# A change to a kernel

A Trainium2 kernel in Tile for eight cores. Each change is traced through the code before it is run; then its result is given, and at the end why.

## The inputs

From the reference program:

~~~python
kernel_name = 'mk_adaln_d1_jaxref_r8_888ff4'
~~~

The reference program's inputs, by name, type and shape, before any split over the cores:

~~~text
L0_attn_x: bfloat16 [1, 2048, 256]
L0_attn_rms_w: bfloat16 [256]
L0_attn_wq: bfloat16 [256, 256]
L0_attn_wk: bfloat16 [256, 64]
L0_attn_wv: bfloat16 [256, 64]
L0_attn_wo: bfloat16 [256, 256]
L0_ffn_gate_weight: bfloat16 [16, 256]
L0_ffn_e_score_correction_bias: bfloat16 [16]
L0_ffn_gate_w: bfloat16 [16, 128, 256]
L0_ffn_up_w: bfloat16 [16, 128, 256]
L0_ffn_down_w: bfloat16 [16, 256, 128]
L0_ffn_sh_gate_w: bfloat16 [256, 256]
L0_ffn_sh_up_w: bfloat16 [256, 256]
L0_ffn_sh_down_w: bfloat16 [256, 256]
L0_c: bfloat16 [1, 256]
L0_wmod: bfloat16 [256, 1536]
~~~

## The kernel

This version passes the check below.

~~~python
import ml_dtypes
import numpy as np
import concourse.bass as bass
from concourse import mybir
from concourse.libnrt import PhysicalAddress, get_dma_mask_from_physical
A = mybir.AluOpType
F = mybir.ActivationFunctionType
X = mybir.AxisListType.X
BF = mybir.dt.bfloat16
F32 = mybir.dt.float32
HF = mybir.dt.float16
AX8 = ("core_a", "core_b", "hbm")
NEG = -1e30
CFG = {'acp': ['V', 'V'], 'x2c': ['V', 'V'], 'dg': ['V', 'V'], 'h': ['V', 'V'], 'r2': ['A', 'P'], 'wdir': [(0, 3), (1, 1), (1, 3)], 'wpool': [(0, 3), (1, 5)]}
LAST = 0
ORDER = """
max:0 xid:0 red:0:2 xid:1 vaug red:0:3 red:0:1 score:0 gate red:0:0 sub:0:2 natdg sub:0:1 exp:0:2 spin:21
spin:10 spin:14 exp:0:1 sub:0:3 spin:22 sub:0:0 exp:0:3 max:1 exp:0:0 gab red:1:2 spin:17 pack gbc red:1:3
spin:18 pv:0:1 packc red:1:0 pv:0:0 woG pv:0:2 pv:0:3 red:1:1 score:1 recip:0 at:0 sub:1:3 trigB sub:1:2
exp:1:3 atr:0 sub:1:1 acp:0 exp:1:2 sub:1:0 waitA aout:0 shw exp:1:1 spin:0 pv:1:2 bn:0 spin:1 exp:1:0 aggr:0
pv:1:1 x2c:0 pv:1:3 r2:0 dsh pv:1:0 spin:6 recip:1 table dg:0 spin:5 at:1 z2:0 h2:0:0 atr:1 spin:23 acp:1
h2:0:1 aout:1 waitB gu:0:3 bn:1 gu:0:2 aggr:1 silu:0:3 vadd:1 x2c:1 r2:1 logits:0 gu:0:4 silu:0:2 act:0:3
tanh:0 uc:0:2 gu:0:7 dg:1 rsc:0 R:0:0 silu:0:4 R:0:1 act:0:2 R:0:2 z2:1 R:0:3 uc:0:4 gu:0:8 R:0:4 h2:1:0
silu:0:7 act:0:4 R:0:5 gu:0:6 h2:1:1 silu:0:8 R:0:6 act:0:7 gu:0:1 silu:0:6 act:0:8 logits:1 uc:0:6 gu:1:1
R:0:7 silu:0:1 R:0:8 act:0:6 tanh:1 R:0:9 gu:1:5 uc:0:1 R:1:0 R:0:10 silu:1:1 R:1:1 rsc:1 R:1:2 gu:1:4 R:0:11
R:1:3 act:0:1 silu:1:5 R:1:4 act:1:1 gu:1:7 act:1:5 silu:1:4 R:1:5 R:0:12 gu:1:8 uc:1:4 R:1:6 R:0:13 silu:1:7
R:1:7 act:1:4 wtr:0 R:1:8 gu:1:0 uc:1:7 wcp:0 R:1:9 silu:1:8 act:1:7 R:1:10 gu:1:2 silu:1:0 act:1:8 gu:1:3
R:1:11 act:1:0 silu:1:2 R:1:12 gu:1:6 uc:1:2 R:1:13 silu:1:3 act:1:2 wb:1:0 silu:1:6 act:1:3 wb:1:3 wbc:1:0
wb:1:1 wei:1:7 down:1:0 uc:1:6 wei:1:3 wb:1:2 down:1:7 act:1:6 wei:1:1 wbc:1:2 wei:1:2 down:1:3 wei:1:8
down:1:1 down:1:2 wei:1:4 wei:1:5 down:1:8 wei:1:6 down:1:4 down:1:6 down:1:5 gu:0:5 fin:1 wei:0:8 wei:0:3
flush gu:0:0 wei:0:6 silu:0:5 wei:0:1 wei:0:4 down:0:8 silu:0:0 wei:0:7 down:0:1 act:0:5 down:0:6 act:0:0
down:0:7 down:0:3 wei:0:5 wei:0:2 down:0:0 down:0:5 down:0:2 down:0:4 fin:0
"""
def input_shard_spec():
    return {
        "L0_ffn_gate_w": (AX8, None, None),
        "L0_ffn_up_w": (AX8, None, None),
        "L0_ffn_down_w": (AX8, None, None),
        "L0_ffn_sh_gate_w": (AX8, None),
        "L0_ffn_sh_up_w": (AX8, None),
        "L0_ffn_sh_down_w": (AX8, None),
    }
def _tables():
    d = np.arange(16)
    inv = 1.0 / 10000.0 ** (np.arange(0, 16, 2) / 16.0)
    sgn = np.where(d % 2 == 0, -1.0, 1.0)
    rope = np.zeros((8, 128, 896), np.float32)
    mask = np.zeros((8, 128, 288 + 512), np.float32)
    i = np.arange(32)[:, None]
    for c in range(8):
        pos = 256 * c - 64 + np.arange(320)
        ang = np.maximum(pos, 0)[None, :] * inv[d // 2][:, None]
        cos, sin = np.cos(ang), np.sin(ang) * sgn[:, None]
        q = np.concatenate([0.25 * cos[:, 64:], -0.25 * sin[:, 64:]], 0)
        rope[c, :, 0:256] = np.tile(q, (4, 1))
        rope[c, :, 256:576] = np.tile(cos, (8, 1))
        rope[c, :, 576:896] = np.tile(np.concatenate([sin, -sin], 0), (4, 1))
        jj = np.arange(96)[None, :]
        for v in range(3):
            ok = (jj >= i) & (jj <= i + 64)
            if c == 0 and v < 2:
                ok = ok & (jj >= 64 - 32 * v)
            mask[c, :, 96 * v : 96 * v + 96] = np.tile(np.where(ok, 0.0, NEG), (4, 1))
        j = np.arange(128)[None, :]
        for v in range(2):
            for t in range(2):
                qi = 32 * t + i
                ok = (j >= qi) & (j <= qi + 64)
                if c == 0 and v == 0:
                    ok = ok & (j >= 64)
                o = 288 + (v * 2 + t) * 128
                mask[c, :, o : o + 128] = np.tile(np.where(ok, 0.0, NEG), (4, 1))
    ident = np.eye(128, dtype=np.float32)
    onehot = np.tile(np.eye(32, dtype=np.float32), (4, 4))
    const = np.concatenate([ident, onehot], 1)
    b = ml_dtypes.bfloat16
    return rope.astype(np.float16), mask.astype(b), const.astype(b)
def kernel(tc, ins, outs):
    nc = tc.nc
    S, V, G, T, SP = nc.scalar, nc.vector, nc.gpsimd, nc.tensor, nc.sync
    x_d = ins["L0_attn_x"][0]
    out = outs[0]
    rope_np, mask_np, const_np = _tables()
    rope_d = nc.inline_tensor(rope_np, name="rope_t")
    mask_d = nc.inline_tensor(mask_np, name="mask_t")
    const_d = nc.inline_tensor(const_np, name="const_t")
    with (
        tc.sbuf_pool(name="sb", bufs=1) as sb,
        tc.sbuf_pool(name="wk", bufs=3) as wk,
        tc.psum_pool(name="ps", bufs=8) as ps,
        tc.tile_pool(name="dr", bufs=1, space=bass.MemoryType.DRAM) as dr,
    ):
        def bank(name, dt=F32):
            return ps.tile([128, 512 if dt == F32 else 1024], dt, name=name, tag="bk")
        def sbt(shape, dt, name):
            return sb.tile(shape, dt, name=name)
        warm = sbt([128, 512], BF, "warm")
        G.memset(warm[:], 0.0)
        epsln = sbt([128, 2], F32, "epsln")
        G.memset(epsln[:, 0:1], 1e-5)
        G.memset(epsln[:, 1:2], 1e-6)
        mhalf = sbt([128, 1], F32, "mhalf")
        G.memset(mhalf[:], -0.5)
        onesm = sbt([128, 128], BF, "onesm")
        G.memset(onesm[:], 1.0 / 256.0)
        xh = sbt([128, 256], BF, "xh")
        G.memset(xh[64:128, :], 0.0)
        gs8 = sbt([128, 2, 8], F32, "gs8")
        G.memset(gs8[:], NEG)
        vaug = sbt([128, 4, 4, 17], HF, "vaug")
        G.memset(vaug[:], 1.0)
        S.preload_act_table_set("natural_log_exp_and_others")
        pid = SP.partition_id()
        xt = sbt([128, 2, 256], BF, "xt")
        const = sbt([128, 256], BF, "const")
        crt = sbt([128, 2], BF, "crt")
        rmt = sbt([128, 2], BF, "rmt")
        gwn = sbt([32, 128], BF, "gwn")
        wmod = sbt([128, 2, 1536], BF, "wmod")
        wm_d = ins["L0_wmod"].rearrange("(c p) n -> p c n", p=128)
        natg = sbt([128, 2, 256], BF, "natg")
        natu = sbt([128, 2, 256], BF, "natu")
        natd = sbt([128, 2, 2, 128], BF, "natd")
        nats = sbt([96, 256], BF, "nats")
        wq = sbt([128, 2, 256], BF, "wq")
        wkb = sbt([128, 2, 64], BF, "wkb")
        wvb = sbt([128, 2, 64], BF, "wvb")
        wo = sbt([128, 2, 256], BF, "wo")
        rope = sbt([128, 896], HF, "rope")
        mask = sbt([128, 800], BF, "mask")
        biasb = sbt([128, 16], BF, "biasb")
        S.dma_start(out=wmod[:, :, 0:512], in_=wm_d[:, :, 0:512])
        S.dma_start(out=crt[:], in_=ins["L0_c"].rearrange("o (c p) -> p (o c)", p=128))
        S.dma_start(out=const[:], in_=const_d[:])
        SP.dma_start(out=xt[:], in_=x_d[bass.ds(pid * 256, 256), :].rearrange("(t p) f -> p t f", p=128))
        SP.dma_start(out=xh[0:64, :], in_=x_d[bass.ds(((pid + 7) % 8) * 256 + 192, 64), :])
        SP.dma_start(out=rmt[:], in_=ins["L0_attn_rms_w"].rearrange("(c p) -> p c", p=128))
        SP.dma_start(out=wkb[:], in_=ins["L0_attn_wk"].rearrange("(c p) n -> p c n", p=128))
        SP.dma_start(out=wq[:], in_=ins["L0_attn_wq"].rearrange("(c p) n -> p c n", p=128))
        SP.dma_start(out=rope[:], in_=rope_d[bass.ds(pid, 1)].rearrange("o p w -> (o p) w"))
        SP.dma_start(out=wvb[:], in_=ins["L0_attn_wv"].rearrange("(c p) n -> p c n", p=128))
        SP.dma_start(out=natg[:], in_=ins["L0_ffn_gate_w"].rearrange("n f h -> f n h"))
        SP.dma_start(out=natu[:], in_=ins["L0_ffn_up_w"].rearrange("n f h -> f n h"))
        SP.dma_start(out=wmod[:, :, 512:1536], in_=wm_d[:, :, 512:1536])
        SP.dma_start(out=mask[:], in_=mask_d[bass.ds(pid, 1)].rearrange("o p w -> (o p) w"))
        SP.dma_start(out=nats[0:32, :], in_=ins["L0_ffn_sh_gate_w"][:])
        SP.dma_start(out=nats[32:64, :], in_=ins["L0_ffn_sh_up_w"][:])
        SP.dma_start(out=nats[64:96, :], in_=ins["L0_ffn_sh_down_w"][:])
        SP.dma_start(out=natd[:], in_=ins["L0_ffn_down_w"].rearrange("n (c p) f -> p n c f", p=128))
        SP.dma_start(out=wo[:], in_=ins["L0_attn_wo"].rearrange("(c p) n -> p c n", p=128))
        SP.dma_start(out=gwn[:], in_=ins["L0_ffn_gate_weight"].rearrange("n (c p) -> (n c) p", p=128))
        SP.dma_start(
            out=biasb[:], in_=ins["L0_ffn_e_score_correction_bias"][:].partition_broadcast(128)
        )
        ident = const[:, 0:128]
        idh = sbt([128, 128], HF, "idh")
        onehot = const[:, 128:256]
        wpkA = sbt([128, 1216], BF, "wpkA")
        wpkB = sbt([128, 512], BF, "wpkB")
        wallA = sbt([128, 8, 1216], BF, "wallA")
        wallB = sbt([128, 8, 512], BF, "wallB")
        fin = [sbt([128, 256], BF, f"fin{t}") for t in range(2)]
        every = [sbt([128, 8, 256], BF, f"every{t}") for t in range(2)]
        with tc.collective(
            replica_groups=[list(range(8))],
            shared_outs=[wallA[:], wallB[:], every[0][:], every[1][:]],
            sems=4,
        ) as cc, tc.manual_schedule(
            engines={mybir.EngineType.PE, mybir.EngineType.Activation, mybir.EngineType.DVE, mybir.EngineType.Pool}
        ):
            wps = bank("wps")
            def spin(k, n=256):
                for _ in range(k):
                    T.matmul(wps[:, 0:n], lhsT=warm[:, 0:128], rhs=warm[:, 0:n], start=True, stop=True)
            spin(11)
            ec = sbt([128, 2], F32, "ec")
            cs = sbt([128, 2], HF, "cs")
            S.activation(out=ec[:], in_=crt[:], func=F.Exp, scale=-1.0)
            S.activation(out=ec[:], in_=ec[:], func=F.Ln, bias=1.0)
            S.activation(out=ec[:], in_=ec[:], func=F.Exp, scale=-1.0)
            for c in range(2):
                S.mul(cs[:, c : c + 1], crt[:, c : c + 1], ec[:, c : c + 1])
            modp = bank("modp")
            for k, j in enumerate((0, 1, 2, 3)):
                for c in range(2):
                    T.matmul(modp[:, k : k + 1], lhsT=wmod[:, c, j * 128 : j * 128 + 128], rhs=cs[:, c : c + 1], start=c == 0, stop=c == 1)
            spin(6)
            st = sbt([128, 3, 6], F32, "st")
            mv = sbt([128, 3, 2], F32, "mv")
            for k, src in enumerate((xt[:, 0, :], xt[:, 1, :], xh[:])):
                V.bn_stats(out=st[:, k, :], in_=src)
            for k in range(3):
                V.bn_aggr(out=mv[:, k, :], in_=st[:, k, :])
            rstd = sbt([128, 3], F32, "rstd")
            S.activation(out=rstd[:], in_=mv[:, :, 1], func=F.Ln, bias=epsln[:, 0:1])
            S.activation(out=rstd[:], in_=rstd[:], func=F.Exp, scale=-0.5)
            xc = sbt([128, 3, 256], HF, "xc")
            dg = sbt([128, 3, 128], HF, "dg")
            for k, src in enumerate((xt[:, 0, :], xt[:, 1, :], xh[:])):
                V.tensor_scalar(out=xc[:, k, :], in0=src, scalar1=mv[:, k, 0:1], scalar2=None, op0=A.subtract)
            for k in range(3):
                V.tensor_scalar(out=dg[:, k, :], in0=ident, scalar1=rstd[:, k : k + 1], scalar2=None, op0=A.mult)
            moda = sbt([128, 2, 2], F32, "moda")
            modr = sbt([128, 2, 2], F32, "modr")
            V.tensor_copy(out=moda[:, 0, :], in_=modp[:, 0:2])
            V.tensor_scalar(out=moda[:, 1, :], in0=modp[:, 2:4], scalar1=1.0, scalar2=None, op0=A.add)
            V.tensor_tensor(out=modr[:], in0=moda[:], in1=rmt[:].unsqueeze(1).broadcast_to([128, 2, 2]), op=A.mult)
            wqA = sbt([128, 4, 2, 4, 2, 16], HF, "wqA")
            wkA = sbt([128, 2, 2, 4, 2, 16], HF, "wkA")
            wks = wkb[:].rearrange("p c (g d) -> p (c g) d", g=4)
            wkd = wkA[:].rearrange("p a c g u d -> p a u (c g) d")
            for a in range(2):
                G.tensor_copy(out=wkd[:, a, a], in_=wks)
                for e in range(2):
                    G.tensor_copy(out=wkd[:, a, 1 - a, :, e::2], in_=wks[:, :, 1 - e :: 2])
            wqs = wq[:].rearrange("p c (g r d) -> p r (c g) d", g=4, r=4)
            wqd = wqA[:].rearrange("p r c g s d -> p s r (c g) d")
            G.tensor_copy(out=wqd[:, 0], in_=wqs)
            G.tensor_copy(out=idh[:], in_=ident)
            biasp = sbt([128, 16], F32, "biasp")
            G.tensor_scalar(out=biasp[:], in0=biasb[:], scalar1=0.5, scalar2=None, op0=A.add)
            zT = [bank(f"zT{c}") for c in range(2)]
            zS = [bank(f"zS{c}") for c in range(2)]
            for z, c in ((zT, 1), (zS, 0), (zT, 0), (zS, 1)):
                if True:
                    cc_ = slice(c * 128, c * 128 + 128)
                    T.matmul(z[c][:, 64:192], lhsT=xc[:, 0, cc_], rhs=dg[:, 0, :], start=True, stop=True)
                    T.matmul(z[c][:, 192:320], lhsT=xc[:, 1, cc_], rhs=dg[:, 1, :], start=True, stop=True)
                    T.matmul(z[c][:, 0:64], lhsT=xc[0:64, 2, cc_], rhs=dg[0:64, 2, 0:64], start=True, stop=True)
            hT = sbt([128, 2, 320], HF, "hT")
            sq = sbt([128, 2, 320], BF, "sq")
            for c in range(2):
                S.activation(out=sq[:, c, :], in_=zS[c][:, 0:320], func=F.Square, scale=moda[:, 1, c : c + 1], bias=moda[:, 0, c : c + 1])
                V.tensor_scalar(out=hT[:, 1 - c, :], in0=zT[1 - c][:, 0:320], scalar1=modr[:, 1, 1 - c : 2 - c], scalar2=modr[:, 0, 1 - c : 2 - c], op0=A.mult, op1=A.add)
            V.tensor_copy(out=wqd[:, 1], in_=wqs)
            kps = [bank("kA"), bank("kB")]
            qps = [bank("q0"), bank("q1")]
            msp = bank("msp")
            def kmm(s, c):
                T.matmul(kps[s][:, 0:320], lhsT=wkA[:, s, c].rearrange("p g u d -> p (g u d)"), rhs=hT[:, c, :], start=c == 1, stop=c == 0)
            def qmm(r):
                for c in range(2):
                    T.matmul(qps[r // 2][:, (r % 2) * 256 : (r % 2) * 256 + 256], lhsT=wqA[:, r, c].rearrange("p g s d -> p (g s d)"), rhs=hT[:, c, 64:320], start=c == 0, stop=c == 1)
            kmm(0, 1)
            kmm(1, 1)
            pw0 = bank("pw0", BF)
            for n in range(2):
                for c in range(2):
                    T.transpose(pw0[:, (n * 2 + c) * 128 : (n * 2 + c + 1) * 128], natg[:, n, c * 128 : c * 128 + 128], ident)
            kmm(0, 0)
            kmm(1, 0)
            for c in range(2):
                T.matmul(msp[:, 0:320], lhsT=onesm[:], rhs=sq[:, c, :], start=c == 0, stop=c == 1)
            for n in range(2):
                for c in range(2):
                    o = 512 + (n * 2 + c) * 128
                    T.transpose(pw0[:, o : o + 128], natu[:, n, c * 128 : c * 128 + 128], ident)
            qmm(2)
            qmm(3)
            qmm(0)
            qmm(1)
            modq = bank("modq")
            for k in range(8):
                for c in range(2):
                    T.matmul(modq[:, k : k + 1], lhsT=wmod[:, c, (4 + k) * 128 : (5 + k) * 128], rhs=cs[:, c : c + 1], start=c == 0, stop=c == 1)
            vps = bank("vp")
            for b in range(4):
                for c in range(2):
                    T.matmul(vps[:, 256 + b : 257 + b], lhsT=sq[:, c, 64 * b : 64 * b + 128], rhs=onesm[:, 0:1], start=c == 0, stop=c == 1)
            for b in range(4):
                for c in range(2):
                    T.matmul(vps[:, b * 64 : b * 64 + 64], lhsT=hT[:, c, 64 * b : 64 * b + 128], rhs=wvb[:, c, :], start=c == 0, stop=c == 1)
            lnms = sbt([128, 320], F32, "lnms")
            rs2 = sbt([128, 320], HF, "rs2")
            S.activation(out=lnms[:], in_=msp[:, 0:320], func=F.Ln, bias=epsln[:, 1:2])
            S.activation(out=rs2[:], in_=lnms[:], func=F.Exp, scale=-0.5)
            q1s = sbt([128, 512], HF, "q1s")
            S.copy(out=q1s[:], in_=qps[1][:])
            modb = sbt([128, 8], F32, "modb")
            S.copy(out=modb[:], in_=modq[:, 0:8])
            S.copy(out=wpkA[:, 0:1024], in_=pw0[:, 0:1024])
            rs2c = sbt([128, 4], F32, "rs2c")
            S.activation(out=rs2c[:], in_=vps[:, 256:260], func=F.Ln, bias=epsln[:, 1:2])
            S.activation(out=rs2c[:], in_=rs2c[:], func=F.Exp, scale=-0.5)
            k1 = sbt([128, 320], HF, "k1")
            k2 = sbt([128, 320], HF, "k2")
            khat = sbt([128, 320], HF, "khat")
            V.tensor_tensor(out=k1[:], in0=kps[0][:, 0:320], in1=rope[:, 256:576], op=A.mult)
            V.tensor_tensor(out=k2[:], in0=kps[1][:, 0:320], in1=rope[:, 576:896], op=A.mult)
            V.tensor_tensor(out=k1[:], in0=k1[:], in1=k2[:], op=A.add)
            qtab = sbt([128, 256], HF, "qtab")
            V.tensor_tensor(out=qtab[:], in0=rope[:, 0:256], in1=rs2[:, 64:320], op=A.mult)
            V.tensor_tensor(out=khat[:], in0=k1[:], in1=rs2[:], op=A.mult)
            qhat = sbt([128, 8, 4, 32], HF, "qhat")
            def op_qh(t):
                cs_ = slice(4 * t, 4 * t + 4)
                for h, srcq in ((0, qps[0]), (1, q1s)):
                    V.tensor_tensor(
                        out=qhat[:, cs_, 2 * h : 2 * h + 2, :].rearrange("p c r q -> p r c q"),
                        in0=srcq[:].rearrange("p (r c q) -> p r c q", r=2, c=8)[:, :, cs_],
                        in1=qtab[:].rearrange("p (c q) -> p c q", c=8)[:, cs_].unsqueeze(1).broadcast_to([128, 2, 4, 32]),
                        op=A.mult,
                    )
            def op_vaug():
                V.tensor_tensor(
                    out=vaug[:, :, :, 0:16], in0=vps[:, 0:256].rearrange("p (b g d) -> p b g d", b=4, g=4),
                    in1=rs2c[:].unsqueeze(2).unsqueeze(3).broadcast_to([128, 4, 4, 16]), op=A.mult,
                )
            op_qh(0)
            op_qh(1)
            modc = modb[:].rearrange("p (a b) -> p a b", a=4)[:, 0::3]
            cbp = sbt([128, 2], F32, "cbp")
            gs = sbt([128, 2, 2], F32, "gs")
            gm = sbt([128, 2, 2], F32, "gm")
            gcol = sbt([128, 2, 2], F32, "gcol")
            gch = sbt([128, 2, 2], HF, "gch")
            G.memset(every[LAST][:], 0.0)
            G.tensor_scalar(out=cbp[:], in0=modb[:, 4:6], scalar1=1.0, scalar2=None, op0=A.add)
            G.tensor_scalar(out=gs[:], in0=modc, scalar1=0.0, scalar2=0.5, op0=A.is_ge, op1=A.subtract)
            G.tensor_scalar(out=gm[:], in0=modc, scalar1=-1.0, scalar2=0.25, op0=A.mult, op1=A.max)
            def op_gate():
                V.tensor_tensor(out=gm[:], in0=gm[:], in1=modc, op=A.max)
                V.scalar_tensor_tensor(out=gcol[:], in0=gm[:], scalar=2.0, in1=gs[:], op0=A.mult, op1=A.mult)
                G.tensor_copy(out=gch[:], in_=gcol[:])
            natdg = sbt([128, 2, 2, 128], BF, "natdg")
            def op_natdg():
              for c in range(2):
                G.tensor_scalar(out=natdg[:, :, c, :], in0=natd[:, :, c, :], scalar1=gcol[:, 1, c : c + 1], scalar2=None, op0=A.mult)
            pws = bank("pws", BF)
            for c in range(2):
                T.transpose(pws[:, c * 96 : c * 96 + 96], nats[0:96, c * 128 : c * 128 + 128], const[0:96, 0:96])
            T.transpose(pws[:, 256:288], gwn[:], const[0:32, 0:32])
            S.copy(out=wpkA[:, 1024:1216], in_=pws[:, 0:192])
            gwT = sbt([128, 2, 16], BF, "gwT")
            S.copy(out=gwT[:], in_=pws[:, 256:288].rearrange("p (n c) -> p c n", c=2))
            wincA = cc.remote_dma_broadcast_einops(wallA[:], wpkA[:], remote_sem=cc.sems[0], repeat="R p f -> S p R f")
            gabS = sbt([128, 512], HF, "gabS")
            gbc = gabS[:, 256:512]
            woG = sbt([128, 2, 256], HF, "woG")
            wincB = []
            B_ = {}
            def op_gab():
                B_["gab"] = gab = bank("gab")
                for k in range(4):
                    T.matmul(gab[:, k * 128 : k * 128 + 128], lhsT=gch[:, k // 2, k % 2 : k % 2 + 1].broadcast_to([128, 128]), rhs=idh[:], start=True, stop=True)
            def op_woG():
                G.tensor_tensor(out=woG[:], in0=wo[:], in1=gabS[:, 0:256].unsqueeze(1).broadcast_to([128, 2, 256]), op=A.mult)
            def op_gbc():
                S.copy(out=gabS[:], in_=B_["gab"][:])
            def op_pack():
                B_["pw1"] = pw1 = bank("pw1", BF)
                for n in range(2):
                    for c in range(2):
                        o = (n * 2 + c) * 128
                        T.transpose(pw1[:, o : o + 128], natdg[:, n, c, :], ident)
            def op_packc():
                S.copy(out=wpkB[:], in_=B_["pw1"][:, 0:512])
            def op_trigB():
                wincB.append(cc.remote_dma_broadcast_einops(wallB[:], wpkB[:], remote_sem=cc.sems[3], repeat="R p f -> S p R f"))
            def op_waitA():
                cc.wait_inc(cc.sems[0], wincA, acquire=[wallA[:]])
            def op_waitB():
                cc.wait_inc(cc.sems[3], wincB[0], acquire=[wallB[:]])
            def op_table():
                S.preload_act_table_set("silu_and_others")
            negm = sbt([128, 8, 4], BF, "negm")
            mb = {}
            def op_max(t):
                gg = range(4)
                mb.update({(t, g): bank(f"mx{t}{g}") for g in gg})
                for ci in range(4):
                    c32 = 4 * t + ci
                    v = min(c32, 2)
                    for g in gg:
                        rows = slice(32 * g, 32 * g + 32)
                        T.matmul(
                            mb[t, g][:, ci * 96 : ci * 96 + 96],
                            lhsT=qhat[rows, c32].rearrange("p r q -> p (r q)"),
                            rhs=khat[rows, 32 * c32 : 32 * c32 + 96],
                            start=ci == 0, stop=False, skip_group_check=True, tile_position=(32 * g, 0),
                        )
                    for g in gg:
                        rows = slice(32 * g, 32 * g + 32)
                        T.matmul(
                            mb[t, g][:, ci * 96 : ci * 96 + 96],
                            lhsT=onehot[rows, :], rhs=mask[rows, 96 * v : 96 * v + 96],
                            start=False, stop=True, skip_group_check=True, tile_position=(32 * g, 0),
                        )
            def op_red(t, g):
                V.tensor_reduce(out=negm[:, 4 * t : 4 * t + 4, g], in_=mb[t, g][:, 0:384].rearrange("p (c k) -> p c k", c=4), axis=X, op=A.max, negate=True)
            sp = {}
            def op_score(t):
                gg = range(4)
                for g in gg:
                    sp[t, g] = bank(f"sc{t}{g}")
                for cj in range(2):
                    c64 = 2 * t + cj
                    for g in gg:
                        rows = slice(32 * g, 32 * g + 32)
                        T.matmul(
                            sp[t, g][:, cj * 256 : cj * 256 + 256],
                            lhsT=khat[rows, 64 * c64 : 64 * c64 + 128],
                            rhs=qhat[rows, 2 * c64 : 2 * c64 + 2].rearrange("p u r q -> p r u q"),
                            start=cj == 0, stop=False, skip_group_check=True, tile_position=(32 * g, 0),
                        )
                    for u in range(2):
                        o = 288 + (min(c64, 1) * 2 + u) * 128
                        for g in gg:
                            rows = slice(32 * g, 32 * g + 32)
                            T.matmul(
                                sp[t, g][:, cj * 256 : cj * 256 + 256].rearrange("p (r u q) -> p u r q", u=2, q=32)[:, u],
                                lhsT=mask[rows, o : o + 128], rhs=onehot[rows, :],
                                start=False, stop=False, skip_group_check=True, tile_position=(32 * g, 0),
                            )
            pts = {}
            def op_sub(t, g):
                for cj in range(2):
                    for u in range(2):
                        c32 = 4 * t + 2 * cj + u
                        T.matmul(
                            sp[t, g][:, cj * 256 : cj * 256 + 256].rearrange("p (r u q) -> p u r q", u=2, q=32)[:, u],
                            lhsT=negm[:, c32, g : g + 1].broadcast_to([128, 128]), rhs=ident,
                            start=False, stop=True, skip_group_check=True,
                        )
            def op_exp(t, g):
                pts[t, g] = wk.tile([128, 2, 4, 64], HF, name=f"pt{g}", bufs=2)
                S.activation(out=pts[t, g][:].rearrange("p c r q -> p (c r q)"), in_=sp[t, g][:], func=F.Exp)
            x2 = {}
            pvb = {}
            def op_pv(t, g):
                if t not in pvb:
                    pvb[t] = bank(f"pv{t}")
                for r in range(4):
                    for cj in range(2):
                        T.matmul(
                            pvb[t][64 * cj : 64 * cj + 64, (g * 4 + r) * 17 : (g * 4 + r) * 17 + 17],
                            lhsT=pts[t, g][:, cj, r, :], rhs=vaug[:, 2 * t + cj, g, :],
                            start=True, stop=True, skip_group_check=True, tile_position=(0, 64 * cj),
                        )
            def two(shape, dt, name):
                return [sbt(shape, dt, f"{name}{t}") for t in range(2)]
            rden, at, aT = two([128, 16], F32, "rden"), two([128, 16, 16], HF, "at"), two([128, 2, 128], HF, "aT")
            st2, mv2, r2 = two([128, 6], F32, "st2"), two([128, 2], F32, "mv2"), two([128, 1], F32, "r2")
            nmu, x2c, dg2 = two([128, 1], F32, "nmu"), two([128, 256], HF, "x2c"), two([128, 128], HF, "dg2")
            h2T = two([128, 2, 128], HF, "h2T")
            def op_recip(t):
                V.reciprocal(out=rden[t][:], in_=pvb[t][:, 0:272].rearrange("p (h d) -> p h d", d=17)[:, :, 16])
            def op_at(t):
                pvv = pvb[t][:, 0:272].rearrange("p (h d) -> p h d", d=17)
                V.tensor_tensor(out=at[t][:], in0=pvv[:, :, 0:16], in1=rden[t][:].unsqueeze(2).broadcast_to([128, 16, 16]), op=A.mult)
            def op_atr(t):
                B_["atp", t] = atp = bank(f"atp{t}", HF)
                atf = at[t][:].rearrange("p h d -> p (h d)")
                for c in range(2):
                    T.transpose(atp[:, c * 128 : c * 128 + 128], atf[:, c * 128 : c * 128 + 128], idh[:])
            def op_acp(t):
                dst, src = aT[t][:].rearrange("p c q -> p (c q)"), B_["atp", t][:, 0:256]
                if CFG["acp"][t] == "A":
                    S.copy(out=dst, in_=src)
                else:
                    V.tensor_copy(out=dst, in_=src)
            def op_xid(t):
                x2[t] = bank(f"x2_{t}")
                if t == 1:
                    T.matmul(x2[t][:, 256:512], lhsT=warm[:, 0:128], rhs=warm[:, 0:256], start=True, stop=False, skip_group_check=True)
                T.matmul(x2[t][:, 0:256], lhsT=ident, rhs=xt[:, t, :], start=True, stop=False, skip_group_check=True)
            def op_spin(k):
                T.matmul(x2[1][:, 256:512], lhsT=warm[:, 0:128], rhs=warm[:, 0:256], start=False, stop=True, skip_group_check=True)
            def op_aout(t):
                for c in range(2):
                    T.matmul(x2[t][:, 0:256], lhsT=aT[t][:, c, :], rhs=woG[:, c, :], start=False, stop=c == 1, skip_group_check=True)
            def op_bn(t):
                V.bn_stats(out=st2[t][:], in_=x2[t][:, 0:256])
            def op_aggr(t):
                V.bn_aggr(out=mv2[t][:], in_=st2[t][:])
            def op_vadd(t):
                V.tensor_scalar(out=r2[t][:], in0=mv2[t][:, 1:2], scalar1=1e-5, scalar2=None, op0=A.add)
            def op_r2(t):
                if CFG["r2"][t] == "P":
                    G.tensor_tensor(out=r2[t][:], in0=r2[t][:], in1=mhalf[:], op=A.pow)
                else:
                    S.activation(out=r2[t][:], in_=mv2[t][:, 1:2], func=F.Ln, bias=epsln[:, 0:1])
                    S.activation(out=r2[t][:], in_=r2[t][:], func=F.Exp, scale=-0.5)
            def op_nm(t):
                V.tensor_scalar(out=nmu[t][:], in0=mv2[t][:, 0:1], scalar1=-1.0, scalar2=None, op0=A.mult)
            def op_x2c(t):
                if CFG["x2c"][t] == "A":
                    S.activation(out=x2c[t][:], in_=x2[t][:, 0:256], func=F.Identity, bias=nmu[t][:])
                else:
                    V.tensor_scalar(out=x2c[t][:], in0=x2[t][:, 0:256], scalar1=mv2[t][:, 0:1], scalar2=None, op0=A.subtract)
            def op_dg(t):
                if CFG["dg"][t] == "A":
                    S.mul(dg2[t][:], ident, r2[t][:])
                else:
                    V.tensor_scalar(out=dg2[t][:], in0=ident, scalar1=r2[t][:], scalar2=None, op0=A.mult)
            z2p = {}
            def op_z2(t):
                split = CFG["h"][t] == "A"
                z0 = bank(f"z2p{t}")
                z2p[t, 0] = z0[:, 0:128]
                z2p[t, 1] = bank(f"z2q{t}")[:, 0:128] if split else z0[:, 128:256]
                for c in range(2):
                    T.matmul(z2p[t, c], lhsT=x2c[t][:, c * 128 : c * 128 + 128], rhs=dg2[t][:], start=True, stop=True)
            def op_h2(t, c):
                if c == 1 and CFG["h"][t] == "A":
                    S.activation(out=h2T[t][:, c, :], in_=z2p[t, c], func=F.Identity, scale=cbp[:, c : c + 1], bias=modb[:, 2 + c : 3 + c])
                else:
                    V.tensor_scalar(out=h2T[t][:, c, :], in0=z2p[t, c], scalar1=cbp[:, c : c + 1], scalar2=modb[:, 2 + c : 3 + c], op0=A.mult, op1=A.add)
            wbs = sbt([128, 2, 16, 128], BF, "wbs")
            lgp = {}
            def op_logits(t):
                lgp[t] = bank(f"lgp{t}")
                for c in range(2):
                    T.matmul(lgp[t][:, 0:16], lhsT=h2T[t][:, c, :], rhs=gwT[:, c, :], start=c == 0, stop=c == 1)
            rops, wgts = {}, {}
            def op_rsc(t):
                G.tensor_scalar(out=rops[t][0][:], in0=rops[t][1][:], scalar1=0.5, scalar2=0.5, op0=A.mult, op1=A.add)
            def op_R(t, i):
                rops[t][2][i]()
            def op_tanh(t):
                def f(n, name):
                    return sbt([128, n], F32, f"{name}{t}")
                th, sc, sfc, mx, sm, g1, g2 = f(16, "th"), f(16, "sc"), f(16, "sfc"), f(8, "mx"), f(8, "sm"), f(4, "g1"), f(4, "g2")
                top, pen, msk, t4, sel, den = f(8, "top"), f(4, "pen"), f(16, "msk"), f(8, "t4"), f(16, "sel"), f(1, "den")
                wgt = sbt([128, 16], BF, f"wgt{t}")
                S.activation(out=th[:], in_=lgp[t][:, 0:16], func=F.Tanh, scale=0.5)
                wgts[t] = wgt
                pr = sfc[:].rearrange("p (g a e) -> p (g a) e", g=4, a=2)
                mxv = mx[:].rearrange("p (g a) -> p g a", a=2)
                smv = sm[:].rearrange("p (g a) -> p g a", a=2)
                g4 = gs8[:, t, 0:4]
                rops[t] = sc, th, [
                    lambda: V.scalar_tensor_tensor(out=sfc[:], in0=th[:], scalar=0.5, in1=biasp[:], op0=A.mult, op1=A.add),
                    lambda: V.tensor_tensor(out=mx[:], in0=pr[:, :, 0], in1=pr[:, :, 1], op=A.max),
                    lambda: V.tensor_tensor(out=sm[:], in0=pr[:, :, 0], in1=pr[:, :, 1], op=A.add),
                    lambda: V.tensor_tensor(out=g1[:], in0=mxv[:, :, 0], in1=mxv[:, :, 1], op=A.add),
                    lambda: V.tensor_tensor(out=g2[:], in0=smv[:, :, 0], in1=smv[:, :, 1], op=A.max),
                    lambda: V.tensor_tensor(out=g4, in0=g1[:], in1=g2[:], op=A.max),
                    lambda: V.max(out=top[:], in_=gs8[:, t, :]),
                    lambda: V.tensor_scalar(out=pen[:], in0=g4, scalar1=top[:, 1:2], scalar2=NEG, op0=A.is_lt, op1=A.mult),
                    lambda: V.tensor_tensor(
                        out=msk[:].rearrange("p (g e) -> p g e", g=4), in0=sfc[:].rearrange("p (g e) -> p g e", g=4),
                        in1=pen[:].unsqueeze(2).broadcast_to([128, 4, 4]), op=A.add,
                    ),
                    lambda: V.max(out=t4[:], in_=msk[:]),
                    lambda: V.scalar_tensor_tensor(out=sel[:], in0=msk[:], scalar=t4[:, 3:4], in1=sc[:], op0=A.is_ge, op1=A.mult, accum_out=den[:]),
                    lambda: V.tensor_scalar(out=den[:], in0=den[:], scalar1=1e-20, scalar2=None, op0=A.add),
                    lambda: V.reciprocal(out=den[:], in_=den[:]),
                    lambda: V.tensor_scalar(out=wgt[:], in0=sel[:], scalar1=den[:], scalar2=2.5, op0=A.mult, op1=A.mult),
                ]
            wscr = [dr.tile([16, 128], BF, name=f"wscr{t}") for t in range(2)]
            def op_wtr(t):
                B_["wt", t] = bank(f"wtp{t}", BF)
                T.transpose(B_["wt", t][0:16, 0:128], wgts[t][:], ident)
            def op_wcp(t):
                wT = sbt([16, 128], BF, f"wT{t}")
                V.tensor_copy(out=wT[:], in_=B_["wt", t][0:16, 0:128])
                SP.dma_start(out=wscr[t][:], in_=wT[:])
                SP.dma_start(
                    out=wbs[:, t].rearrange("p n k -> p (n k)"),
                    in_=wscr[t][:].rearrange("n k -> (n k)").partition_broadcast(128),
                )
            def op_wb(t, q):
                B_["wb", t, q] = wb = bank(f"wb{t}{q}")
                for k in range(4):
                    e = 4 * q + k
                    T.matmul(wb[:, k * 128 : k * 128 + 128], lhsT=wgts[t][:, e : e + 1].broadcast_to([128, 128]), rhs=ident, start=True, stop=True)
            def op_wbc(t, q):
                S.copy(out=wbs[:, t, 4 * q : 4 * q + 4].rearrange("p n k -> p (n k)"), in_=B_["wb", t, q][:])
            shw = sbt([128, 2, 2, 256], BF, "shw")
            dsh = sbt([128, 2, 256], BF, "dsh")
            NP = 9
            def op_shw():
                for c in range(2):
                    G.tensor_copy(
                        out=shw[:, :, c, :].rearrange("p k (r f) -> p k r f", r=8),
                        in_=wallA[:, :, 1024 + c * 96 : 1024 + c * 96 + 64].rearrange("p r (k f) -> p k r f", k=2),
                    )
            def op_dsh():
                for e in range(2):
                    G.tensor_tensor(
                        out=dsh[:, e, :].rearrange("p (r f) -> p r f", r=8), in0=wallA[:, :, 1024 + e * 96 + 64 : 1024 + e * 96 + 96],
                        in1=gbc.rearrange("p (r f) -> p r f", r=8), op=A.mult,
                    )
            def wslice(p, kind, e, c):
                if p == 0:
                    return shw[:, kind, c, 128 * e : 128 * e + 128]
                o = kind * 512 + (e * 2 + c) * 128
                return wallA[:, p - 1, o : o + 128]
            def dslice(p, e):
                if p == 0:
                    return dsh[:, e, :]
                return wallB[:, p - 1, e * 256 : e * 256 + 256]
            act = [sbt([128, NP, 256], BF, f"act{t}") for t in range(2)]
            acw = [sbt([128, NP, 256], BF, f"acw{t}") for t in range(2)]
            gu = {}
            def op_gu(t, p):
                bk = gu[t, p] = bank(f"gu{t}{p}")
                for kind in range(2):
                    for e in range(2):
                        o = (2 * kind + e) * 128
                        for c in range(2):
                            T.matmul(bk[:, o : o + 128], lhsT=wslice(p, kind, e, c), rhs=h2T[t][:, c, :], start=c == 0, stop=c == 1)
            s_, u_ = {}, {}
            def op_silu(t, p):
                s_[t, p] = wk.tile([128, 256], BF, name="s_", bufs=6)
                S.activation(out=s_[t, p][:], in_=gu[t, p][:, 0:256], func=F.Silu)
            def op_uc(t, p):
                u_[t, p] = wk.tile([128, 256], BF, name="u_", bufs=6)
                S.copy(out=u_[t, p][:], in_=gu[t, p][:, 256:512])
            def op_act(t, p):
                if (t, p) in u_:
                    G.tensor_tensor(out=act[t][:, p, :], in0=u_[t, p][:], in1=s_[t, p][:], op=A.mult)
                else:
                    V.tensor_tensor(out=act[t][:, p, :], in0=gu[t, p][:, 256:512], in1=s_[t, p][:], op=A.mult)
            def op_wei(t, p):
                q, k = (p - 1) // 2, (2 * p - 2) % 4
                e3 = "p (e k) -> p e k"
                direct = (t, q) in CFG["wdir"] and ("wb", t, q) in B_
                if direct:
                    w = B_["wb", t, q][:, k * 128 : k * 128 + 256].rearrange(e3, e=2)
                else:
                    w = wbs[:, t, 2 * p - 2 : 2 * p, :]
                eng = G if (t, p) in CFG["wpool"] and not direct else V
                eng.tensor_tensor(out=acw[t][:, p, :].rearrange(e3, e=2), in0=act[t][:, p, :].rearrange(e3, e=2), in1=w, op=A.mult)
            def op_down(t, p):
                a = act[t] if p == 0 else acw[t]
                for e in range(2):
                    T.matmul(x2[t][:, 0:256], lhsT=a[:, p, e * 128 : e * 128 + 128], rhs=dslice(p, e), start=False, stop=e == 1, skip_group_check=True)
            incs = []
            def fin_to_rank0(t):
                S.copy(out=every[t][:, 0, :], in_=x2[t][:, 0:256])
                for arm in tc.SwitchCoreId([mybir.EngineType.Pool], n=256):
                    pa, rank = arm.pa, arm.logical % 8
                    chip = [PhysicalAddress.from_rid_pnc(pa.rid, c, pa.node_id) for c in range(8)]
                    by_rank = {a.to_logical() % 8: a for a in chip}
                    dst = by_rank[0]
                    masks = {r: get_dma_mask_from_physical(a.phys, dst.phys) for r, a in by_rank.items()}
                    if rank:
                        cc.remote_dma(
                            every[t][:, rank, :], every[t][:, 0, :], remote_sem=cc.sems[1 + t],
                            pid=dst.pnc, routing_id=dst.rid, dma_engine_mask=masks[rank],
                        )
                    else:
                        cc.wait_inc(cc.sems[1 + t], sum(masks[r].bit_count() for r in range(1, 8)), acquire=[every[t][:]])
                SP.dma_start(out=out[0].rearrange("(r t p) f -> t p r f", r=8, t=2)[t], in_=every[t][:])
            def op_fin(t):
                if t == LAST:
                    return fin_to_rank0(t)
                S.copy(out=fin[t][:], in_=x2[t][:, 0:256])
                incs.append((t, cc.remote_dma_broadcast_einops(every[t][:], fin[t][:], remote_sem=cc.sems[1 + t], repeat="R p f -> S p R f")))
            def flush():
                t, inc = incs.pop(0)
                cc.wait_inc(cc.sems[1 + t], inc, acquire=[every[t][:]])
                SP.dma_start(out=out[0].rearrange("(r t p) f -> t p r f", r=8, t=2)[t], in_=every[t][:])
            table = {k[3:]: f for k, f in locals().items() if k.startswith("op_")}
            for item in ORDER.split():
                name, *args = item.split(":")
                if name == "flush":
                    flush()
                else:
                    table[name](*map(int, args))
~~~

## The check

Each version is built for the chip and then run in the instruction-level simulator with its race detector on. The run must end, and the outputs must be finite and agree with the reference within bounds. A version can fail by a data race, a semaphore race, a deadlock, NaN or inf, wrong values, a read of memory that it has not written, or a refusal by the build. The simulator fills memory that was never written with NaN and refuses most reads of bytes that still belong to an earlier tile. Tile gives a tile its slot at its first write; tiles of one tag take their slots in the order in which the code first writes them, while other ready work may be reordered; a deadlock over slots is found when the kernel is built.

## Change 1, to the kernel above

~~~diff
--- before.py
+++ after.py
@@ -28,8 +28,8 @@
 R:1:11 act:1:0 silu:1:2 R:1:12 gu:1:6 uc:1:2 R:1:13 silu:1:3 act:1:2 wb:1:0 silu:1:6 act:1:3 wb:1:3 wbc:1:0
 wb:1:1 wei:1:7 down:1:0 uc:1:6 wei:1:3 wb:1:2 down:1:7 act:1:6 wei:1:1 wbc:1:2 wei:1:2 down:1:3 wei:1:8
 down:1:1 down:1:2 wei:1:4 wei:1:5 down:1:8 wei:1:6 down:1:4 down:1:6 down:1:5 gu:0:5 fin:1 wei:0:8 wei:0:3
-flush gu:0:0 wei:0:6 silu:0:5 wei:0:1 wei:0:4 down:0:8 silu:0:0 wei:0:7 down:0:1 act:0:5 down:0:6 act:0:0
-down:0:7 down:0:3 wei:0:5 wei:0:2 down:0:0 down:0:5 down:0:2 down:0:4 fin:0
+gu:0:0 wei:0:6 silu:0:5 wei:0:1 wei:0:4 down:0:8 silu:0:0 wei:0:7 down:0:1 act:0:5 down:0:6 act:0:0 down:0:7
+down:0:3 wei:0:5 wei:0:2 down:0:0 down:0:5 down:0:2 down:0:4 fin:0
 """
 def input_shard_spec():
     return {
@@ -314,7 +314,6 @@
             gm = sbt([128, 2, 2], F32, "gm")
             gcol = sbt([128, 2, 2], F32, "gcol")
             gch = sbt([128, 2, 2], HF, "gch")
-            G.memset(every[LAST][:], 0.0)
             G.tensor_scalar(out=cbp[:], in0=modb[:, 4:6], scalar1=1.0, scalar2=None, op0=A.add)
             G.tensor_scalar(out=gs[:], in0=modc, scalar1=0.0, scalar2=0.5, op0=A.is_ge, op1=A.subtract)
             G.tensor_scalar(out=gm[:], in0=modc, scalar1=-1.0, scalar2=0.25, op0=A.mult, op1=A.max)
@@ -630,7 +629,7 @@
             incs = []
             def fin_to_rank0(t):
                 S.copy(out=every[t][:, 0, :], in_=x2[t][:, 0:256])
-                for arm in tc.SwitchCoreId([mybir.EngineType.Pool], n=256):
+                for arm in tc.SwitchCoreId([mybir.EngineType.Pool, mybir.EngineType.SP], n=256):
                     pa, rank = arm.pa, arm.logical % 8
                     chip = [PhysicalAddress.from_rid_pnc(pa.rid, c, pa.node_id) for c in range(8)]
                     by_rank = {a.to_logical() % 8: a for a in chip}
@@ -642,15 +641,16 @@
                             pid=dst.pnc, routing_id=dst.rid, dma_engine_mask=masks[rank],
                         )
                     else:
+                        flush(0)
                         cc.wait_inc(cc.sems[1 + t], sum(masks[r].bit_count() for r in range(1, 8)), acquire=[every[t][:]])
-                SP.dma_start(out=out[0].rearrange("(r t p) f -> t p r f", r=8, t=2)[t], in_=every[t][:])
+                        SP.dma_start(out=out[0].rearrange("(r t p) f -> t p r f", r=8, t=2)[t], in_=every[t][:])
             def op_fin(t):
                 if t == LAST:
                     return fin_to_rank0(t)
                 S.copy(out=fin[t][:], in_=x2[t][:, 0:256])
                 incs.append((t, cc.remote_dma_broadcast_einops(every[t][:], fin[t][:], remote_sem=cc.sems[1 + t], repeat="R p f -> S p R f")))
-            def flush():
-                t, inc = incs.pop(0)
+            def flush(k):
+                t, inc = incs[k]
                 cc.wait_inc(cc.sems[1 + t], inc, acquire=[every[t][:]])
                 SP.dma_start(out=out[0].rearrange("(r t p) f -> t p r f", r=8, t=2)[t], in_=every[t][:])
             table = {k[3:]: f for k, f in locals().items() if k.startswith("op_")}
~~~

### Trace

1. Hunks in order.
(a) `ORDER` loses the `flush` item between `wei:0:3` and `gu:0:0`; the rest is only rewrapped.
(b) `G.memset(every[LAST][:], 0.0)` goes. It touched `every[0]`, [128, 8, 256] bf16, on Pool.
(c) `tc.SwitchCoreId` gains `mybir.EngineType.SP`.
(d) The rank 0 arm gains `flush(0)`, and the output DMA of `every[t]` moves into that arm.
(e) `flush()` becomes `flush(k)`, with `incs[k]` in place of `incs.pop(0)`.
No PSUM bank, pool tag, shape or slot count changes.

2. Names and trace order. `fin:1` comes before `fin:0` in `ORDER`. `op_fin(1)` has t = 1, not `LAST` = 0, so it appends `(1, inc)` to `incs`. `op_fin(0)` then calls `fin_to_rank0(0)`. Does `incs[0]` exist there? Yes, it is `(1, inc)`. `flush` is defined after `fin_to_rank0` in the same function, but it is looked up at call time, so the closure resolves. The loop's `flush()` without an argument would raise an error, but no item named `flush` remains in `ORDER`.

3. Repeated tracing. With n=256 arms, `arm.logical % 8` is 0 for 32 of them. The first of them calls `flush(0)`, the next calls it again, and so on through all 32. With `pop(0)` the second call would find an empty list. `incs[k]` leaves the entry in place, so all 32 calls succeed. The other 224 arms issue one `cc.remote_dma` each, as before.

4. The removed memset. Who reads `every[0]` now? On rank r = 1..7, `S.copy(out=every[t][:, 0, :], ...)` writes slice 0 and `cc.remote_dma(every[t][:, rank, :], every[t][:, 0, :], ...)` reads only slice 0. Slices 1..7 stay unwritten there, and the DMA that read all eight of them on every rank now lies under `else:`. On rank 0, slice 0 comes from the copy and slices 1..7 from the seven senders. `cc.wait_inc(cc.sems[1 + t], sum(...), acquire=[every[t][:]])` precedes the read. A read of unwritten bytes is thus excluded on each rank. As to the remote write's order against earlier local writes, there is now no local memset of slices 1..7 on rank 0 that it could race with.

5. The engines in the switch. The output DMA is issued on SP and therefore needs SP to branch too; hunk (c) supplies it. `cc.wait_inc` with `acquire` is the ordered predecessor of the SP read, through the tile dependency on `every[t]`. The ScalarE copy of slice 0 lies outside the switch, before it. The new instructions' neighbours in the arm are: wait on `sems[2]`, DMA of `every[1]`, wait on `sems[1]`, DMA of `every[0]`. The two DMAs target different t rows of `out` and read different tiles, so they do not conflict. How SP's DMA semaphores are balanced between arms is in lines not printed; Pool's remote DMA already sits in only some arms.

6. Can it hang? Rank 0 waits on `sems[2]` for the broadcasts of `fin:1`. Every rank issues that broadcast at `fin:1`, outside any arm, before its own `fin:0`. Rank 0 then waits on `sems[1]` for seven senders, and each sender needs only its own `x2[0]` copy. No sender waits on anything rank 0 does after its wait. There is no cycle.

7. What of ranks 1..7 and `sems[2]`? `cc.remote_dma_broadcast_einops(every[t][:], fin[t][:], remote_sem=cc.sems[1 + t], repeat="R p f -> S p R f")` sends to all eight ranks, so rank 5, say, receives writes into its `every[1]` and increments of its own `cc.sems[2]`. Before the change, `flush()` ran on all ranks, and `cc.wait_inc(cc.sems[1 + t], inc, ...)` met every one of those increments. Now `flush(0)` lies under `else:` of `if rank:`. For rank 5 the only remaining instruction of the arm is the send on `sems[1]`. No line on rank 5 waits on `sems[2]`.

8. Does another wait cover it? `waitA` is on `sems[0]` and `waitB` on `sems[3]`; both concern earlier transfers. The send in the arm targets rank 0 and says nothing about arrivals at rank 5. A slow rank 3 may send its `fin[1]` after rank 5 has left the collective. So the increments of `sems[2]` on seven cores, and the writes into `every[1]` there, are ordered with nothing at that core's end. The Trainium skill, in the page "DMA: Bandwidth & Descriptors", makes the full completion count the only sign that data has landed, and that count is no longer awaited there. In the earlier code each core waited for every increment it received: `sems[0]`, `sems[2]` and `sems[3]` everywhere, `sems[1]` on rank 0, the only receiver. This change breaks that pairing for `sems[2]` alone. Whether the exit of `tc.collective` or the kernel tail clears or reuses these semaphores without a barrier among cores is not printed; if it does, the clear races with the late increments.

9. Is the data itself harmed? `every[1]` is read by no one on ranks 1..7 after the change, and its bytes come from a `bufs=1` pool under its own name, so no later tile takes the slot. A data race between two accesses is therefore not visible; what remains is the semaphore.

10. Outputs of ranks 1..7. Their `out` is now never written. In the passing code those ranks stored zeros plus their own slice in row group 0 for t = 0, which differs from the full result, so values on those ranks cannot have been compared. If finiteness were examined on every rank, an unwritten `out` would give NaN. The former full write on all ranks makes that possible but does not show it.

11. Weighing. Rank 0's own result is complete: both halves are awaited and stored. The fault that the printed lines show is the unwaited `sems[2]` on ranks 1..7, a wait removed while its increments stay. That would be met at the end of the collective, if the clear there is checked against increments. An unwritten `out` on other ranks is the lesser risk. The forecast is a semaphore race, with a pass not far behind, since the deciding exit code is unseen.

Verdict before the run: it fails with a semaphore race (chance of passing: 42 in 100).

### Result

The version failed with a semaphore race.

~~~text
concourse.bass_interp.WorkerRaceCondition: Worker process crashed during simulation: 2 (exit code 1), 3 (exit code 1), 4 (exit code 1), 6 (exit code 1), 7 (exit code 1), 8 (exit code 1)
Worker 2 raised bass_rust.SemaphoreRace: SP (I-4737) waits for semaphore $103 collective_2_88 >= 16, which counts Pool (I-2380) (incremented it to 18), but core 1 (I-1074), which incremented it to 2, is not ordered after it: on hardware it may land before the wait and be what the wait sees instead.
(The other workers' errors are in this exception's `raised`, and on stderr.)
~~~

## Trying a fix

Steps 7 and 8 found it: `sems[2]`, likely $103, is announced only under `else:`. Core 1's arrival makes 2; the join's padding on Pool, likely I-2380, adds 16, giving 18. SP's wait for 16 can thus pass on padding. Every rank must announce the 16 outside the switch.

~~~diff
--- before.py
+++ after.py
@@ -649,8 +649,9 @@
                     return fin_to_rank0(t)
                 S.copy(out=fin[t][:], in_=x2[t][:, 0:256])
-                incs.append((t, cc.remote_dma_broadcast_einops(every[t][:], fin[t][:], remote_sem=cc.sems[1 + t], repeat="R p f -> S p R f")))
+                inc = cc.remote_dma_broadcast_einops(every[t][:], fin[t][:], remote_sem=cc.sems[1 + t], repeat="R p f -> S p R f")
+                cc.wait_inc(cc.sems[1 + t], inc, acquire=[every[t][:]])
+                incs.append(t)
             def flush(k):
-                t, inc = incs[k]
-                cc.wait_inc(cc.sems[1 + t], inc, acquire=[every[t][:]])
+                t = incs[k]
                 SP.dma_start(out=out[0].rearrange("(r t p) f -> t p r f", r=8, t=2)[t], in_=every[t][:])
             table = {k[3:]: f for k, f in locals().items() if k.startswith("op_")}
~~~

Every rank now announces the 16 arrivals on `sems[2]` once, before the switch, so no arm differs there and no padding is added. Rank 0's DMA of `every[1]` still waits through `acquire`; the other ranks meet the count at the kernel's end. `sems[1]` keeps its padding, but ranks 1 to 7 receive nothing on it. The remaining risks are the never written `out` on those ranks and the SP branch, both smaller than the fault removed. Chance of passing: 84 in 100.

The patched version passed the check.

The pass confirms that announcing the count on every rank is enough; it does not confirm which instructions carry the message's numbers, which the try marked as likely. The try's "must announce the 16 outside the switch" is too strict: arms that all announce the same total are not padded either. The patched version was not run on a chip. The patch cures the fault and adds no executed wait ahead of the switch. It gives up nothing of the change: the stores stay in rank 0's arms, and the memset stays out. `sems[1]` needs no mending.

## Why change 1 failed

Deciding rule, from the tools: arms may announce different totals on one semaphore, and the join pads the smaller ones up to the largest. A remote increment that a wait for that count does not count, and that nothing orders against the wait or the increments that it counted, is reported. The padding is harmless on a core that receives no remote increments there, or where each one that the wait did not count is ordered after the wait or after the increments that it counted.

In the passing kernel `flush` stood outside the switch, so every core announced the 16 of `sems[2]` alike and no arm was padded on it.

On a chip nothing printed shows a stale read of `every[1]`, since ranks 1 to 7 never read it.

The trace in hindsight. Steps 7 and 8 decided it: right semaphore and right ranks, wrong mechanism.

Step 7, "No line on rank 5 waits on `sems[2]`", and step 8, "that count is no longer awaited there", hold for the lines as written but not for the built program: the join pads those arms and SP does wait for 16. Step 11's "the unwaited `sems[2]`" repeats this, and the clear at the collective's end was a guess about unseen lines; the message names a wait.

Step 5, "wait on `sems[2]`, DMA of `every[1]`", is false as a list of instructions: `cc.wait_inc` executes nothing here, and the DMA itself waits.

Steps 3 and 6 recount correctly: 32, 224, seven senders. Step 10's doubt is settled: the patched version also leaves `out` unwritten on ranks 1 to 7, and it passes.

To carry over. When a `cc.wait_inc` moves into some arms of a core switch, compare the totals that the arms announce on each semaphore, and check whether cores in the arms that get padded still receive remote increments on it.
